# A change to a kernel

A Trainium2 kernel in raw Bass. Each change is traced through the code before it is run; then its result is given, and at the end why.

## The kernel

This version passes the check below. Parts that the changes do not touch are left out, as marked.

~~~python
import concourse.bass as bass
from concourse import mybir
from contextlib import ExitStack
INPUTS = ['x', 'src', 'dst', 'edge_attr_3', 'L0_gnn_W1', 'L0_gnn_b1', 'L0_gnn_W2',
          'L0_mix_Wq', 'L0_mix_Wk', 'L0_mix_Wv', 'L0_mix_Wo', 'L0_mix_bo', 'L0_mix_ln1_g', 'L0_mix_ln1_b',
          'L0_mix_W1', 'L0_mix_b1', 'L0_mix_W2', 'L0_mix_b2', 'L0_mix_ln2_g', 'L0_mix_ln2_b',
          'L0_ffn_gate_w', 'L0_ffn_gate_b', 'L0_ffn_w1', 'L0_ffn_b1', 'L0_ffn_w2', 'L0_ffn_b2',
          'L0_ffn_gamma', 'L0_ffn_beta']
def build(nc, x, src, dst, edge_attr, gnn_W1, gnn_b1, gnn_W2,
          Wq, Wk, Wv, Wo, bo, ln1_g, ln1_b, W1, b1, W2, b2, ln2_g, ln2_b,
          gate_w, gate_b, ew1, eb1, ew2, eb2, gamma, beta, out):
    f32, f32r, bf16, i32 = mybir.dt.float32, mybir.dt.float32r, mybir.dt.bfloat16, mybir.dt.int32
    ALU, ACT, AX = mybir.AluOpType, mybir.ActivationFunctionType, mybir.AxisListType
    ds = bass.ds
    N, D = x.shape
    T = 125
    NT = N // T
    GT = 5
    NG = NT // GT
# ... lines 20 to 29 left out
    ET = 125
# ... lines 31 to 41 left out
    EA = 3
    NE, F = ew1.shape[0], ew1.shape[2]
    NFE = F // 128
    SL = 128
    MT = (2 * N + NE * (SL - 1)) // SL
# ... lines 47 to 53 left out
    slot_in = dram("slot_in", (MT * SL, D), f32)
    slot_out = dram("slot_out", (MT * SL, D), f32)
    with ExitStack() as ctx:
        def sb(name, shape, dt=f32):
            return ctx.enter_context(nc.sbuf_tensor(name, shape, dt))
        def pb(name, shape, dt=f32):
            return ctx.enter_context(nc.psum_tensor(name, shape, dt))
        def sem(name):
            return ctx.enter_context(nc.semaphore(name))
        X = sb("X", [T, NT * D])
        agg = sb("agg", [T, NT * D])
# ... lines 65 to 83 left out
        hn = sb("hn", [T, GT, D])
        es = sb("es", [T, GT, D])
        qe = sb("qe", [T, GT, D])
        TT = sb("TT", [128, KD, GT * T])
        QT = sb("QT", [128, KD, GT * T])
        V5 = sb("V5", [T, GT, KD, 129])
        eT = sb("eT", [128, KD, GT * T])
        hid = sb("hid", [128, NF, GT * T])
        M_s = sb("M_s", [128, KD, D])
        st5 = sb("st5", [T, GT, 6])
        mv5 = sb("mv5", [T, GT, 2])
        std5 = sb("std5", [T, GT])
        mvA = sb("mvA", [T, NT, 2])
        stdA = sb("stdA", [T, NT])
        rstd_t = sb("rstd_t", [T, NT])
        st5b = sb("st5b", [T, GT, 6])
        mv5b = sb("mv5b", [T, GT, 2])
        std5b = sb("std5b", [T, GT])
        rs5b = sb("rs5b", [T, GT])
# ... lines 103 to 176 left out
        gam_s = sb("gam_s", [T, D])
        bet_s = sb("bet_s", [T, D])
# ... lines 179 to 196 left out
        ejf = sb("ejf", [1, MT])
        ej_row = sb("ej_row", [1, MT], i32)
        pos1f = sb("pos1f", [T, NT])
# ... lines 200 to 207 stand in the diff
        W2e = [W2_s[:, NFE * i:NFE * i + NFE, :] for i in range(2)] + [
            SC[:, 2 * KD * F + NFE * D * i:2 * KD * F + NFE * D * (i + 1)].rearrange("p (c d) -> p c d", d=D) for i in range(2)]
        b1e = [sb(f"b1e{i}", [128, NFE]) for i in range(XB)]
        b2e = [sb(f"b2e{i}", [128, D])[:, :] for i in range(2)] + [eT[:, i, 0:D] for i in range(2)]
        xs = [sb(f"xs{i}", [128, D])[:, :] for i in range(2)] + [TT[:, i, 0:D] for i in range(2)]
# ... lines 213 to 218 stand in the diff
        x_in = [sem(f"x_in{i}") for i in range(NG)]
        gw_in, par_in, dst_in, br_in, late_in = sem("gw_in"), sem("par_in"), sem("dst_in"), sem("br_in"), sem("late_in")
# ... lines 221 to 227 stand in the diff
        base_step, bc_ready, bc_cp = sem("base_step"), sem("bc_ready"), sem("bc_cp")
        t_step, t_idx, rows_in, t_cast, t_T, t_cp, a_split, rounds_done = (sem(n) for n in (
            "t_step", "t_idx", "rows_in", "t_cast", "t_T", "t_cp", "a_split", "rounds_done"))
        a_out = [sem(f"a_out{i}") for i in range(2)]
        st_ready, e_done, z_done, r_done, lo_done, oh_done, s_done, acc_done = (sem(n) for n in (
            "st_ready", "e_done", "z_done", "r_done", "lo_done", "oh_done", "s_done", "acc_done"))
        g_in = [sem(f"g_in{i}") for i in range(PG * ST)]
        at_in = [sem(f"at_in{i}") for i in range(PG)]
        settle_pool, settle_dve, settle_act, settle_pe = (sem(f"settle_{n}") for n in ("pool", "dve", "act", "pe"))
        lnc_done = sem("lnc_done")
        ring_full, ring_act, row_full, row_dve = (sem(n) for n in ("ring_full", "ring_act", "row_full", "row_dve"))
        hn_done = sem("hn_done")
        wA_in, wQ_in, wF_in = sem("wA_in"), sem("wQ_in"), sem("wF_in")
        a_stat, a_aggr, a_mv, a_std, a_rstd = (sem(n) for n in ("a_stat", "a_aggr", "a_mv", "a_std", "a_rstd"))
        b_stat, b_aggr, b_std, b_rstd = (sem(n) for n in ("b_stat", "b_aggr", "b_std", "b_rstd"))
        l_init, k_max, m_new, nb_done, cd_done, m_cp, corr_done = (sem(n) for n in (
            "l_init", "k_max", "m_new", "nb_done", "cd_done", "m_cp", "corr_done"))
        cn_done, rk_done = sem("cn_done"), sem("rk_done")
        q_max, q_exp, q_sum, q_rec, q_norm = (sem(n) for n in ("q_max", "q_exp", "q_sum", "q_rec", "q_norm"))
# ... lines 247 to 253 stand in the diff
            "fi_in", "f_u", "f_stat", "f_aggr", "f_std", "f_rstd", "f_n", "out_done", "fp_cp"))
        def tile(buf, t, n=1):
            return buf[:, ds(t * D, n * D)]
        RING_GA, RING_GB = 2 * GT + 4, 3 * GT + 2 * NF
        ROW_GA, ROW_GB = GT + 2, 3 * GT
        RING_A, RING_L = NT, NG * RING_GA + 1 + NG * RING_GB
# ... lines 260 to 262 left out
        HN_L = 3 * NT
# ... lines 264 to 268 left out
        RING_B, ROW_B = RING_M + 1, ROW_M + GT + KD
# ... lines 270 to 281 left out
        def pe_edges(ge, group, s, first=False):
# ... lines 283 to 293 left out
        def dve_low(ge, s):
            for k in range(2):
                nc.vector.wait_ge(r_done, ge * 2 + (k + 1))
                nc.vector.scalar_tensor_tensor(zl[:, k, :], z[:, k, :], 0.0, zr[:, s, k, :].bitcast(f32), ALU.max, ALU.subtract).then_inc(lo_done, 1)
        def dve_acc(ge, reg):
# ... lines 299 to 301 left out
            nc.vector.tensor_tensor(part, sum_bank[0:T, 0:D], part, ALU.add).then_inc(acc_done, 1)
# ... lines 303 to 309 left out
        def dve_edges(e, ge, group, s, first=False, last=False):
# ... lines 311 to 314 left out
            for k in range(2):
# ... lines 316 to 318 left out
                nc.vector.tensor_tensor(z[:, k, :], edge_bank[k][0:ET, :],
                                        G[:, ST * s + 2 * k:ST * s + 2 * k + 2, :].rearrange("p j d -> p (j d)"),
                                        ALU.add).then_inc(z_done, 1)
# ... lines 322 to 326 left out
        def pool_edges(r):
            def group(e, ge, s):
                nc.gpsimd.tensor_copy(stage[s][:, :], src_T[:, ds(e * (PG * ST), PG * ST)]).then_inc(st_ready, 1)
# ... lines 330 to 342 left out
        def sp_attr(ge, e, s, first=False):
# ... lines 344 to 366 left out
        def dve_tables_b(r):
# ... lines 368 to 372 left out
            rows = attr_rows.rearrange("p (c e a) -> p c a e", e=ET, a=EA)
# ... lines 374 to 434 left out
        def _(sp):
# ... lines 436 to 459 left out
            sp.dma_start(gw_s[:, :, :], gate_w.rearrange("(k p) e -> p k e", p=128)).then_inc(late_in, 16)
            sp.dma_start(gb_s[:, :], gate_b.unsqueeze(0).to_broadcast([T, NE])).then_inc(late_in, 16)
            sp.dma_start(gam_s[:, :], gamma.unsqueeze(0).to_broadcast([T, D])).then_inc(late_in, 16)
            sp.dma_start(bet_s[:, :], beta.unsqueeze(0).to_broadcast([T, D])).then_inc(late_in, 16)
# ... lines 464 to 468 left out
            for i in range(8):
                sp.dma_start(slot_in.rearrange("(a i p) d -> i p a d", i=8, p=128)[i],
                             zerob[:, :].unsqueeze(1).to_broadcast([128, MT // 8, D])).then_inc(slots_zero, 16)
# ... lines 472 to 488 left out
            with sp.Fori(0, NG) as g:
                for j in range(GT):
                    sp.wait_ge(row_dve, g * GT + j + 2)
                    sp.dma_start(P_d[ds((g * GT + j) * T, T), :], es[:, j, :]).then_inc(p_out[j], 16)
            sp.wait_ge(xcopied, NT + GT)
            sp.dma_start(xn_d.rearrange("(t p) d -> p t d", p=T), X[:, :].rearrange("p (t d) -> p t d", d=D)).then_inc(xn_out, 16)
# ... lines 495 to 516 left out
            with sp.Fori(EG_LAST + 1, NEG) as g:
# ... lines 518 to 520 left out
            with sp.Fori(0, NG) as g:
                sp.wait_ge(row_dve, g * (2 * GT) + ROW_C + 1)
                sp.dma_start(es[:, :, :], xn_d[ds(g * GT * T, GT * T), :].rearrange("(t p) d -> p t d", p=T)).then_inc(c_in, 16)
                sp.dma_start(qe[:, :, :], x[ds(g * GT * T, GT * T), :].rearrange("(t p) d -> p t d", p=T)).then_inc(c_in, 16)
            def store_tile(m, s):
                sp.dma_start(slot_out[ds(m * SL, SL), :], yo[s][:, :]).then_inc(yo_out[s], 16)
            def expert_tile(m, s, first=False):
                ex = sp.value_load(ej_row[0:1, ds(m, 1)], min_val=0, max_val=NE - 1)
                if not first:
                    sp.wait_ge(row_dve, m + (ROW_E + 2 - XB))
                    store_tile(m - XB, s % 2)
                load(xs[s], slot_in[ds(m * SL, SL), :], xs_in[s])
                load(W1e[s], ew1[ds(ex, 1)].rearrange("o (k p) f -> p (o k) f", p=128), w1_in[s])
                load(b1e[s][:, :], eb1[ds(ex, 1), :].rearrange("o (p c) -> p (o c)", c=NFE), w1_in[s])
# ... lines 535 to 541 stand in the diff
                for s in range(XB):
                    expert_tile(i * XB + s, s)
            for s in range(XB):
                sp.wait_ge(row_dve, MT + (ROW_E + 2 - XB + s))
# ... lines 546 to 553 stand in the diff
            for t, v in ((ident, 0.0), (identb, 0.0), (headmask, 1.0), (tri, 1.0)):
                pool.memset(t[:, :], v).then_inc(cdep, 1)
            pool.memset(ones[:, :], 1.0).then_inc(consts, 1)
            pool.memset(onesb[:, :], 1.0).then_inc(consts, 1)
            pool.memset(epsc[:, :], EPS).then_inc(consts, 1)
            pool.memset(V5[:, :, :, 128:129], 1.0).then_inc(consts, 1)
# ... lines 560 to 583 left out
            pool.memset(agg[:, :], 0.0).then_inc(consts, 1)
# ... lines 585 to 588 left out
            for q in range(4):
                for j in range(3):
                    for h in range(KD):
                        o = 32 * q + 9 * j
                        pool.tensor_copy(WS[:, h, q, o:o + 9].rearrange("p (i c) -> p i c", c=EA),
                                         wparts[:, j, h, 0:EA].unsqueeze(1).to_broadcast([128, 3, EA])).then_inc(ws_done, 1)
                        pool.tensor_copy(WS[:, h, q, 32 * q + 27 + j:32 * q + 28 + j], wparts[:, j, h, EA:EA + 1]).then_inc(ws_done, 1)
            for j in range(GT):
                pool.wait_ge(p_out[j], 16 * NG + 16)
            pool.wait_ge(t_cp, 5)
            pool_edges(0)
# ... lines 600 to 637 stand in the diff
            act.sem_inc(xcopied, GT)
            act.wait_ge(wT_T, 1)
            act.activation(W1T[:, :, :].rearrange("p k d -> p (k d)"), bank[6][:, :], ACT.Copy).then_inc(wT_cp, 1)
            for i in range(2):
                act.wait_ge(wT_T, 2 + i)
                act.activation(W2T[:, 2 * i:2 * i + 2, :].rearrange("p k d -> p (k d)"), bank[7 if i == 0 else 5][:, :], ACT.Copy).then_inc(wT_cp, 1)
            def std(to, var, s):
                act.activation(to, var, ACT.Sqrt, bias=epsc[0:T, :]).then_inc(s, 1)
# ... lines 646 to 649 left out
                                         bias=shift(k), scale=gain(k))
                ins.then_inc(ring_act, 1)
            def copy_tile(u, loc, to, w, parts=128):
# ... lines 653 to 661 stand in the diff
                    act.activation(tile(X, g * GT + j), hn[:, j, :], ACT.Copy).then_inc(xcopied, 1)
                    copy_tile(g * GT + j, j, TT[:, :, j * T:(j + 1) * T], T)
            act.wait_ge(ws_done, 49)
            act.activation(Wst[:, :], bank[5][:, :].bitcast(bf16), ACT.Copy).then_inc(wT_cp, 1)
# ... lines 666 to 674 left out
            with act.Fori(0, L) as l:
                act.wait_ge(ring_act, l * RING_L + (RING_A + 1))
                act.sem_inc(settle_act, 1)
                act.activation(lnc[:, :], lnp[:, ds(l * 8, 8)], ACT.Copy).then_inc(lnc_done, 1)
                act.activation(b1c[:, :], b1_s[:, ds(l * NF, NF)], ACT.Copy).then_inc(lnc_done, 1)
                act.wait_ge(lnc_done, l * 2 + 2)
                act.sem_inc(settle_act, 1)
                def ln_col(w, k):
                    return lnc[:, 2 * w + k:2 * w + k + 1]
                act.wait_ge(a_mv, l * NG + NG)
                std(stdA[:, :], mvA[:, :, 1], a_std)
                both(l * EG_L + EG_FIRST)
                def normalised(u, loc):
                    for j in range(GT):
                        features(u + j, loc + j, j, lambda k: ln_col(0, k), lambda k: ln_col(1, k))
# ... lines 690 to 704 left out
                def q_softmax(r, n):
                    act.wait_ge(row_dve, r + GT + 1)
                    act.sem_inc(settle_act, 1)
                    act.activation(qe[:, :, :], qe[:, :, :], ACT.Exp, scale=SCALE).then_inc(q_exp, 1)
# ... lines 709 to 713 left out
                def second(g, last=False):
                    n0, u0 = l * NT + g * GT, l * RING_L + g * RING_GB + (RING_A + RING_B)
# ... lines 716 to 719 left out
                    act.wait_ge(b_aggr, n0 + GT)
# ... lines 721 to 742 left out
            with act.Fori(EG_LAST, NEG) as e:
                both(e)
            more_rounds(act, act_tables, lambda r: both(r * NEG), lambda e, ge: both(ge), lambda r: both(r * NEG + (NEG - 1)))
            with act.Fori(0, NG) as g:
# ... lines 747 to 756 left out
                std(std5[:, :], mv5[:, :, 1], c_std)
                for j in range(GT):
                    act.wait_ge(hn_done, g * GT + (HN_C + j + 1))
                    copy_tile(pt0 + 2 * GT + j, 2 * GT + j, TT[:, :, j * T:(j + 1) * T], T)
                act.activation(tile(agg, g * GT, GT), hn[:, :, :].rearrange("p j d -> p (j d)"), ACT.Copy).then_inc(c_zcp, 1)
# ... lines 762 to 771 stand in the diff
            def hidden(u, s):
                act.wait_ge(ring_full, u + 1)
# ... lines 774 to 783 left out
            with act.Fori(0, MT // XB - 1) as i:
# ... lines 785 to 788 left out
            with act.Fori(0, NG) as g:
                act.wait_ge(f_aggr, g * GT + GT)
                std(std5b[:, :], mv5b[:, :, 1], f_std)
        @block.tensor
        def _(pe):
            pe.sem_inc(s_done, 2)
            pe.sem_inc(cn_done, 1)
# ... lines 796 to 819 left out
            def tile_T(u, loc, rows, parts=T):
                to = slot(u, loc)
# ... lines 822 to 824 left out
            def row(u, loc, products, cols=D, parts=T):
                to = row_slot(u, loc)
# ... lines 827 to 830 left out
            with pe.Fori(0, NG) as g:
                for j in range(GT):
                    pe.wait_ge(hn_done, g * GT + j + 1)
# ... lines 834 to 854 left out
            with pe.Fori(0, L) as l:
# ... lines 856 to 858 left out
                def normalised(h, u, loc):
                    for j in range(GT):
                        pe.wait_ge(hn_done, h + j + 1)
                        tile_T(u + j, loc + j, hn[:, j, :])
                normalised(l * HN_L + NT, l * RING_L + RING_A, 0)
                with pe.Fori(0, NG) as g:
# ... lines 865 to 867 left out
                    for pc, (a, b) in enumerate(PC):
                        for h in range(KD):
                            loc = 2 * pc + h
                            pe.wait_ge(ring_act, u0 + 1)
                            to = slot(u0 + loc, loc)
# ... lines 873 to 879 left out
                    for pc, (a, b) in enumerate(PC):
                        for j in range(a, b):
                            loc = 4 + j
                            pe.wait_ge(ring_act, u0 + (2 * pc + 3))
                            to = slot(u0 + loc, loc)
# ... lines 885 to 888 left out
                    for pc, (a, b) in enumerate(PC):
                        to = row_slot(r0 + GT + pc, GT + pc)
# ... lines 891 to 906 left out
                to = slot(uM, 0)
# ... lines 908 to 918 left out
                def second(g, last=False):
                    n0, h0 = l * NG + g, l * HN_L + g * (2 * GT) + (2 * NT + GT)
# ... lines 921 to 935 left out
                    for f in range(NF):
                        for pc, (a, b) in enumerate(PC):
                            loc = 2 * GT + 2 * f + pc
                            pe.wait_ge(ring_act, u0 + GT + b + 1)
                            to = slot(u0 + loc, loc)
# ... lines 941 to 961 left out
            def pe_first(r):
                pe.wait_ge(t_cp, r * 5 + 5)
                pe.sem_inc(settle_pe, 1)
# ... lines 965 to 969 left out
            pe.wait_ge(late_in, 64)
            with pe.Fori(0, NG) as g:
# ... lines 972 to 981 left out
                for j in range(GT):
                    pe.wait_ge(hn_done, g * GT + (HN_C + j + 1))
# ... lines 984 to 1009 left out
            def expert_tile(m, mi, s, first=False, last=False):
                u = m * 2 + (RING_E + 1)
                pe.wait_ge(ring_act, u + 1 if first else u)
# ... lines 1013 to 1015 left out
                if not first:
# ... lines 1017 to 1021 left out
            expert_tile(0, 0, 0, first=True)
            with pe.Fori(0, MT // XB - 1) as i:
# ... lines 1024 to 1030 left out
        @block.vector
        def _(dve):
            dve.sem_inc(z_done, 4)
# ... lines 1034 to 1040 stand in the diff
            for j in range(GT):
                dve.sem_inc(p_out[j], 16)
            chain = [0]
# ... lines 1044 to 1050 left out
            dve.tensor_reduce(hl[:, 0:EC], dt, AX.X, ALU.max)
            link(dve.tensor_reduce(hl[:, EC:2 * EC], dt, AX.X, ALU.min))
            link(dve.tensor_tensor(above, hl[:, :].unsqueeze(2).to_broadcast([EP, 2 * EC, NT - 1]),
                                   thr[:, :].unsqueeze(1).to_broadcast([EP, 2 * EC, NT - 1]), ALU.is_ge))
            link(dve.tensor_reduce(hlb[:, :], above, AX.X, ALU.add))
            link(dve.scalar_tensor_tensor(hlb[:, 0:EC], hlb[:, 0:EC], 1.0, hlb[:, EC:2 * EC], ALU.add, ALU.subtract))
            dve.tensor_tensor(spread, ident[0:EP, 0:EP].unsqueeze(1).to_broadcast([EP, 2 * EC, EP]),
                              hlb[:, :].unsqueeze(2).to_broadcast([EP, 2 * EC, EP]), ALU.mult).then_inc(bc_ready, 1)
# ... lines 1059 to 1063 left out
            dve.tensor_tensor(w4r[:, :, :], w4[:, :, :], wparts[:, 0, :, :], ALU.subtract).then_inc(wparts_done, 1)
# ... lines 1065 to 1067 left out
            dve.tensor_tensor(wparts[:, 2, :, :], w4r[:, :, :], wparts[:, 1, :, :], ALU.subtract).then_inc(wparts_done, 1)
# ... lines 1069 to 1071 left out
            dve.tensor_tensor(browr[:, :], browf[:, :], bparts[:, 0, :], ALU.subtract).then_inc(brp_done, 1)
# ... lines 1073 to 1075 left out
            dve.tensor_tensor(bparts[:, 2, :], browr[:, :], bparts[:, 1, :], ALU.subtract).then_inc(brp_done, 1)
# ... lines 1077 to 1081 left out
            link(dve.tensor_tensor_scan(cum[:, :], n_bc, n_bc, 0.0, ALU.add, ALU.max))
            dve.tensor_scalar(rjunk[:, :], thr2[:, :], cum[0:1, NS - 1:NS], None, ALU.is_lt, ALU.add, accum_out=rcnt[:, :])
            link(dve.tensor_tensor(junk, n_bc, cum[:, :], ALU.subtract))
            dve.tensor_copy(rounds_i[:, :], rcnt[:, :]).then_inc(rounds_done, 1)
            link(dve.tensor_tensor(junk, junk, lo_bc, ALU.add))
            dve.memset(dg[:, NS - 1:NS], 0.0)
            link(dve.tensor_tensor(dg[:, 0:NS - 1], junk[:, 1:NS], junk[:, 0:NS - 1], ALU.subtract))
            dve_tables_a(0)
            def aggregate(s_stat, s_aggr, n, st, mv):
                for j in range(GT):
                    dve.wait_ge(s_stat, n + j + 1)
                    dve.sem_inc(settle_dve, 1)
                    dve.bn_aggr(mv[:, j, :], st[:, j, :]).then_inc(s_aggr, 1)
            def stats(rows, s_stat, s_aggr, n, st, mv):
                dve.sem_inc(settle_dve, 1)
# ... lines 1097 to 1121 stand in the diff
                dve_edges(e * PG + s, group * PG + s, group, s, first=first, last=last)
            def both(e, group, first=False, last=False):
                for s in range(PG):
                    edges(e, group, s, first=first and s == 0, last=last and s == PG - 1)
            for e in range(EG_FIRST):
                both(e, e, first=e == 0)
            dve.wait_ge(xcopied, NT + GT)
            for i in range(2):
                dve.wait_ge(a_out[i], AC // 2 * 48)
# ... lines 1131 to 1137 stand in the diff
                both(l * EG_L + EG_FIRST, l * EG_L + EG_FIRST)
                dve.memset(ctxS[:, :, :], 0.0).then_inc(l_init, 1)
# ... lines 1140 to 1149 stand in the diff
                def first(g, after):
                    eg = l * EG_L + g + (EG_FIRST + EG_A)
                    u0, r0, q0 = l * RING_L + g * RING_GA + (RING_A + GT), l * ROW_L + g * ROW_GA + ROW_A, l * (2 * NG) + g * 2
                    for pc, (a, b) in enumerate(PC):
                        for h in range(KD):
                            loc = 2 * pc + h
                            dve.wait_ge(ring_full, u0 + loc + 1)
                            dve.reduce_max(pm[:, h:h + 1], RING[loc % 3][:, 0:(b - a) * T], axis=AX.X).then_inc(k_max, 1)
# ... lines 1158 to 1162 left out
                        dve.tensor_scalar(nb[:, pc, :], mN[:, :], -SCALE, None, ALU.mult).then_inc(nb_done, 1)
                        dve.wait_ge(nb_done, q0 + pc + 1)
                        dve.scalar_tensor_tensor(cdiff[:, pc, :], mO[:, :], SCALE, nb[:, pc, :], ALU.mult, ALU.add).then_inc(cd_done, 1)
                        dve.wait_ge(cd_done, q0 + pc + 1)
                        dve.tensor_copy(mO[:, :], mN[:, :]).then_inc(m_cp, 1)
                        for j in range(a, b):
                            dve.wait_ge(row_full, r0 + j + 1)
                            dve.tensor_copy(V5[:, j, :, 0:128], ROW[j % 2][0:T, 0:D].rearrange("p (k n) -> p k n", k=KD)).then_inc(row_dve, 1)
                    edges(eg, eg, 0)
                    dve.wait_ge(row_full, r0 + GT)
                    dve.sem_inc(settle_dve, 1)
# ... lines 1174 to 1189 left out
                def queries(r, rloc, n):
                    for j in range(GT):
                        q_ps = heads(ROW[(rloc + j) % 2][0:T, 0:D])
                        dve.wait_ge(row_full, r + j + 1)
                        dve.reduce_max(qm[:, j, :], q_ps, axis=AX.X).then_inc(q_max, 1)
                        dve.wait_ge(q_max, n * GT + j + 1)
                        dve.tensor_tensor(heads(qe[:, j, :]), q_ps, per_head(qm[:, j, :]), ALU.subtract).then_inc(row_dve, 1)
                def q_softmax(n):
                    dve.wait_ge(q_exp, n + 1)
                    dve.reduce_sum(qs[:, :, :].rearrange("p j h -> p (j h)"), all_heads, axis=AX.X).then_inc(q_sum, 1)
                    dve.wait_ge(q_sum, n + 1)
                    dve.reciprocal(qr[:, :, :], qs[:, :, :]).then_inc(q_rec, 1)
                    dve.wait_ge(q_rec, n + 1)
                    dve.tensor_tensor(all_heads, all_heads, qr[:, :, :].rearrange("p j h -> p (j h)").unsqueeze(2).to_broadcast([T, GT * H, DH]),
                                      ALU.mult).then_inc(q_norm, 1)
                rM, eM = l * ROW_L + (ROW_A + ROW_M), l * EG_L + (EG_FIRST + EG_M)
                dve.wait_ge(row_dve, rM + 1)
                dve.reciprocal(rk[:, :], ctxS[:, :, 128]).then_inc(rk_done, 1)
                dve.tensor_tensor(ctxN[:, :, :], ctxS[:, :, 0:128], headmask[:, :].unsqueeze(1).to_broadcast([128, KD, 128]),
                                  ALU.mult).then_inc(cn_done, 1)
# ... lines 1210 to 1214 left out
                for h in range(KD):
                    dve.wait_ge(row_full, rM + (GT + h + 1))
                    dve.tensor_scalar(M_s[:, h, :], ROW[(GT + h) % 2][:, 0:D], rk[:, h:h + 1], None, ALU.mult).then_inc(row_dve, 1)
                def second(g, last=False):
                    n0, lg = l * NT + g * GT, l * NG + g
# ... lines 1220 to 1224 left out
                    def with_stats(write, written, s_stat, s_aggr, n, st, mv):
                        def stat(j):
                            dve.wait_ge(row_dve, written(j))
                            dve.sem_inc(settle_dve, 1)
                            dve.bn_stats(st[:, j, :], tile(X, g * GT + j)).then_inc(s_stat, 1)
# ... lines 1230 to 1235 left out
                    def residual(j, loc):
                        dve.wait_ge(row_full, r0 + loc + 1)
                        dve.tensor_tensor(tile(X, g * GT + j), ROW[loc % 2][0:T, 0:D], tile(X, g * GT + j), ALU.add).then_inc(row_dve, 1)
                    with_stats(lambda j: residual(j, j), lambda j: r0 + j + 2, b_stat, b_aggr, n0, st5b, mv5b)
                    dve.wait_ge(b_std, lg + 1)
                    dve.reciprocal(rs5b[:, :], std5b[:, :]).then_inc(b_rstd, 1)
                    dve.wait_ge(b_rstd, lg + 1)
                    dve.wait_ge(b_aggr, n0 + GT)
                    for j in range(GT):
                        dve.tensor_scalar(hn[:, j, :], tile(X, g * GT + j), mv5b[:, j, 0:1], rs5b[:, j:j + 1],
                                          ALU.subtract, ALU.mult).then_inc(hn_done, 1)
                    step(0)
                    step(1)
                    if not last:
                        dve.wait_ge(ring_full, u0 + 2 * GT)
                        dve.sem_inc(settle_dve, 1)
                        normalised(g + 1)
# ... lines 1253 to 1258 left out
                    def output(j):
                        if j % 2:
                            step(6 + j // 2)
                        if j == 1 and not last:
# ... lines 1263 to 1269 stand in the diff
            for e in range(EG_LAST, NEG):
                both(e, e, last=e == NEG - 1)
            dve_acc(NPAIR - 1, block_of(NPAIR - 1))
# ... lines 1273 to 1279 left out
            more_rounds(dve, tables, lambda r: both(0, r * NEG, first=True), lambda e, ge: both(e, ge), dve_last)
            dve.wait_ge(late_in, 64)
            with dve.Fori(0, NG) as g:
                r0 = g * (2 * GT) + ROW_C
                dve.tensor_copy(hn[:, :, :].rearrange("p j d -> p (j d)"), tile(agg, g * GT, GT)).then_inc(c_agg, 1)
# ... lines 1285 to 1290 left out
                dve.reciprocal(rn[:, :], nrm[:, :]).then_inc(c_rn, 1)
                dve.wait_ge(c_rn, g * 2 + 2)
                dve.wait_ge(c_in, g * 32 + 32)
                for j in range(GT):
                    dve.scalar_tensor_tensor(HL[:, j, :], HL[:, j, :], rn[:, j:j + 1], qe[:, j, :], ALU.mult, ALU.add).then_inc(c_y, 1)
                for j in range(GT):
                    dve.wait_ge(c_y, g * (2 * GT) + j + 1)
                    dve.tensor_tensor(tile(X, g * GT + j), HL[:, j, :], tile(X, g * GT + j), ALU.add).then_inc(c_y, 1)
# ... lines 1299 to 1301 left out
                dve.reciprocal(rs5b[:, :], std5[:, :]).then_inc(c_rstd, 1)
                dve.wait_ge(c_rstd, g + 1)
                for j in range(GT):
                    dve.tensor_scalar(hn[:, j, :], tile(X, g * GT + j), mv5[:, j, 0:1], rs5b[:, j:j + 1],
                                      ALU.subtract, ALU.mult).then_inc(hn_done, 1)
                for j in range(GT):
                    dve.wait_ge(row_full, r0 + GT + j + 1)
                    dve.tensor_tensor(LG[:, ds((g * GT + j) * NE, NE)], ROW[(GT + j) % 2][0:T, 0:NE], gb_s[:, :], ALU.add).then_inc(row_dve, 1)
# ... lines 1310 to 1328 left out
            dve.tensor_tensor(e21[:, :], m2[:, :], m1[:, :], ALU.subtract).then_inc(r_mask, 1)
            dve.tensor_tensor(mask, sel1, sel2, ALU.add).then_inc(r_mask, 1)
# ... lines 1331 to 1340 left out
            then(dve.tensor_tensor(nge, cumt[:, NT - 1, :].unsqueeze(2).to_broadcast([T, NE, NT]),
                                   thr3[:, :].unsqueeze(1).to_broadcast([T, NE, NT]), ALU.is_gt))
            then(dve.tensor_reduce(te[:, :], nge, AX.X, ALU.add))
            then(dve.tensor_tensor_scan(ce[:, :], onee[:, 0:NE], te[:, :], 0.0, ALU.mult, ALU.add))
            then(dve.tensor_tensor(ste[:, :], ce[:, :], te[:, :], ALU.subtract))
            then(dve.tensor_scalar(ste[:, :], ste[:, :], float(SL), None, ALU.mult))
            then(dve.tensor_tensor(slotp, tiles3(RING[0]), cumt, ALU.add))
            then(dve.tensor_tensor(slotp, slotp, tot, ALU.subtract))
            then(dve.tensor_tensor(slotp, slotp, per_expert(ste[:, :]), ALU.add))
            for sel, posf, pos in ((sel1, pos1f, pos1), (sel2, pos2f, pos2)):
                then(dve.tensor_tensor(rtmp, sel, slotp, ALU.mult))
                then(dve.tensor_reduce(posf[:, :], rtmp, AX.X, ALU.add))
                dve.tensor_copy(pos[:, :], posf[:, :]).then_inc(r_pos, 1)
            then(dve.tensor_tensor(ejc, ce[0:1, :].unsqueeze(1).to_broadcast([1, MT, NE]),
                                   jt[0:1, :].unsqueeze(2).to_broadcast([1, MT, NE]), ALU.is_le))
            then(dve.tensor_reduce(ejf[:, :], ejc, AX.X, ALU.add))
            dve.tensor_scalar(ej_row[:, :], ejf[:, :], float(NE - 1), None, ALU.min).then_inc(r_pos, 1)
            with dve.Fori(0, MT // XB) as i:
                for s in range(XB):
                    dve.wait_ge(row_full, i * XB + (s + ROW_E + 1))
# ... lines 1361 to 1388 stand in the diff
    from concourse.bass_utils import run_bass_kernel_spmd
    nc = bacc.Bacc("TRN2", target_bir_lowering=False, num_devices=1)
# ... lines 1391 to 1399 left out
~~~

## The check

Each version is built for the chip and then run in the instruction-level simulator with its race detector on. The run must end, and the outputs must be finite and agree with the reference within bounds. A version can fail by a data race, a semaphore race, a deadlock, NaN or inf, wrong values, a read of memory that it has not written, or a refusal by the build. The simulator fills memory that was never written with NaN and refuses most reads of bytes that still belong to an earlier tile. The race detector takes semaphore waits and drains, with what follows from them, as order. Queue order serves between TensorE's matmuls and transposes, except in the row-tile case below; on another engine it does not order a compute instruction's write after an earlier compute instruction's read, whatever the distance. It also counts as data races, when nothing orders them, two engines on one PSUM bank and 32-partition quadrant, reads included; two matmuls from different row tiles of one tiling mode into one bank and quadrant; and two Pool instructions in which different Q7 cores both read or both write the same 16 partitions, the cores being counted from each operand's start partition. A wait on an engine's compute instruction covers its earlier compute instructions. Most reads of SBUF or PSUM bytes last written under another tensor's name are refused, padding included.

## Change 1, to the kernel above

~~~diff
--- before.py
+++ after.py
@@ -200,8 +200,8 @@
         pos2f = sb("pos2f", [T, NT])
         pos1 = sb("pos1", [T, NT], i32)
         pos2 = sb("pos2", [T, NT], i32)
-        ps1 = sb("ps1", [T, GT], i32)
-        ps2 = sb("ps2", [T, GT], i32)
+        ps1, ps2 = ([sb(f"ps{k}_{i}", [T, GT], i32) for i in range(2)] for k in (1, 2))
+        ZS = [hn, V5[:, :, :, :].rearrange("p j k n -> p (j k n)")[:, 0:GT * D].rearrange("p (j d) -> p j d", d=D)]
         XB = 4
         W1e = [W1_s[:, :, F * i:F * i + F] for i in range(2)] + [
             SC[:, KD * F * i:KD * F * (i + 1)].rearrange("p (k f) -> p k f", f=F) for i in range(2)]
@@ -213,6 +213,7 @@
         xT = [sb(f"xT{i}", [128, KD, SL]) for i in range(2)]
         hT = [QT[:, i, 0:NFE * SL].rearrange("p (c n) -> p c n", n=SL) for i in range(2)]
         yo = [sb(f"yo{i}", [128, D]) for i in range(2)]
+        fo = ZS[1]
         u5 = SC[0:T, 0:GT * D].rearrange("p (j d) -> p j d", d=D)
         zerob = yo[0]
         browf, browr = (xT[i][0:2 * L, :, :].rearrange("p k n -> p (k n)") for i in range(2))
@@ -221,7 +222,7 @@
         consts, cdep, wparts_done, ws_done, wT_T, wT_cp = (sem(n) for n in ("consts", "cdep", "wparts_done", "ws_done", "wT_T", "wT_cp"))
         brp_done, brow_out, brow_z = sem("brp_done"), sem("brow_out"), sem("brow_z")
         pid_done, r_mask = sem("pid_done"), sem("r_mask")
-        pstat, paggr, pstd, prstd, xcopied = (sem(n) for n in ("pstat", "paggr", "pstd", "prstd", "xcopied"))
+        pstat, paggr, p_mv, pstd, prstd, xcopied = (sem(n) for n in ("pstat", "paggr", "p_mv", "pstd", "prstd", "xcopied"))
         p_out = [sem(f"p_out{i}") for i in range(GT)]
         xn_out, arest_out, slots_zero = sem("xn_out"), sem("arest_out"), sem("slots_zero")
         zmade = sem("zmade")
@@ -247,7 +248,8 @@
         c_in, c_agg, c_ss, c_nrm, c_rn, c_y, c_stat, c_aggr, c_std, c_rstd, c_zcp = (sem(n) for n in (
             "c_in", "c_agg", "c_ss", "c_nrm", "c_rn", "c_y", "c_stat", "c_aggr", "c_std", "c_rstd", "c_zcp"))
         r_step, r_exp, r_rank, r_pos, r_thr = (sem(n) for n in ("r_step", "r_exp", "r_rank", "r_pos", "r_thr"))
-        zs_cp, zs_free, ps_cp, sc_out = sem("zs_cp"), sem("zs_free"), sem("ps_cp"), sem("sc_out")
+        xb_done, zs_cp, zs_free, ps_cp = sem("xb_done"), sem("zs_cp"), sem("zs_free"), sem("ps_cp")
+        sc_out = [sem(f"sc_out{i}") for i in range(2)]
         xs_in, w1_in, w2_in = ([sem(f"{n}_in{i}") for i in range(XB)] for n in ("xs", "w1", "w2"))
         yo_out = [sem(f"yo_out{i}") for i in range(2)]
         fi_in, f_u, f_stat, f_aggr, f_std, f_rstd, f_n, out_done, fp_cp = (sem(n) for n in (
@@ -535,7 +537,8 @@
                 load(W2e[s], ew2[ds(ex, 1)].rearrange("o (p c) d -> p (o c) d", c=NFE), w2_in[s])
                 load(b2e[s], eb2[ds(ex, 1), :].to_broadcast([128, D]), w2_in[s])
             sp.wait_ge(r_pos, 3)
-            sp.wait_ge(sc_out, 2 * NT * 16)
+            for s in range(2):
+                sp.wait_ge(sc_out[s], (NG + 1 - s) // 2 * (2 * GT * 16))
             for s in range(XB):
                 expert_tile(s, s, first=True)
             with sp.Fori(1, MT // XB) as i:
@@ -546,8 +549,8 @@
                 store_tile(MT - XB + s, s % 2)
             with sp.Fori(0, NG) as g:
                 for j in range(GT):
-                    sp.wait_ge(f_n, g * (4 * GT) + 4 * j + 4)
-                    sp.dma_start(out[ds((g * GT + j) * T, T), :], u5[:, j, :]).then_inc(out_done, 16)
+                    sp.wait_ge(f_n, g * (2 * GT) + (GT + j + 1))
+                    sp.dma_start(out[ds((g * GT + j) * T, T), :], fo[:, j, :]).then_inc(out_done, 16)
             sp.wait_ge(out_done, NT * 16 + 16)
         @block.gpsimd
         def _(pool):
@@ -600,38 +603,51 @@
             more_rounds(pool, pool_tables_a, pool_edges, None, lambda r: None)
             pool.wait_ge(r_pos, 2)
             pool.wait_ge(slots_zero, 8 * 16)
-            pool.sem_inc(zs_free, 1)
-            with pool.Fori(0, NG) as g:
-                pool.tensor_copy(ps1[:, :], pos1[:, ds(g * GT, GT)]).then_inc(ps_cp, 1)
-                pool.tensor_copy(ps2[:, :], pos2[:, ds(g * GT, GT)]).then_inc(ps_cp, 1)
-                v = pool.snap(g * 2 + 2)
+            pool.sem_inc(zs_free, 2)
+            def scatter(g, s, i=None, first=False):
+                for pos, to in ((pos1, ps1[s]), (pos2, ps2[s])):
+                    pool.tensor_copy(to[:, :], pos[:, ds(g * GT, GT)]).then_inc(ps_cp, 1)
+                v = pool.snap(g * 2 + 2) if not first else 2
                 pool.wait_ge(ps_cp, v)
                 pool.sem_inc(settle_pool, 1)
-                v = pool.snap(g + 1)
+                v = pool.snap(g + 1) if not first else 1
                 pool.wait_ge(zs_cp, v)
                 pool.sem_inc(settle_pool, 1)
                 for j in range(GT):
-                    for p in (ps1, ps2):
-                        pool.indirect_dma_start(slot_in[:, :], bass.IndirectOffsetOnAxis(ap=p[:, j:j + 1], axis=0),
-                                                hn[:, j, :], None).then_inc(sc_out, 16)
-                v = pool.snap(g * (2 * GT * 16) + 2 * GT * 16)
-                pool.wait_ge(sc_out, v)
-                pool.sem_inc(zs_free, 1)
+                    for to in (ps1[s], ps2[s]):
+                        pool.indirect_dma_start(slot_in[:, :], bass.IndirectOffsetOnAxis(ap=to[:, j:j + 1], axis=0),
+                                                ZS[s][:, j, :], None).then_inc(sc_out[s], 16)
+                if not first:
+                    v = pool.snap((i + 1) * (2 * GT * 16))
+                    pool.wait_ge(sc_out[1 - s], v)
+                    pool.sem_inc(zs_free, 1)
+            scatter(0, 0, first=True)
+            with pool.Fori(0, NG // 2) as i:
+                scatter(i * 2 + 1, 1, i)
+                scatter(i * 2 + 2, 0, i)
+            pool.wait_ge(late_in, 64)
+            pool.tensor_tensor(X[:, :].rearrange("p (t d) -> p t d", d=D), X[:, :].rearrange("p (t d) -> p t d", d=D),
+                               bet_s[:, :].unsqueeze(1).to_broadcast([T, NT, D]), ALU.add).then_inc(xb_done, 1)
+            for s in range(2):
+                pool.wait_ge(sc_out[s], (NG + 1 - s) // 2 * (2 * GT * 16))
             for s in range(2):
                 pool.wait_ge(yo_out[s], MT // 2 * 16 + 16)
             with pool.Fori(0, NG) as g:
-                v = pool.snap(g + 1)
-                pool.wait_ge(f_rstd, v)
+                v = pool.snap(g * (2 * GT) + 2)
+                pool.wait_ge(f_u, v)
                 pool.sem_inc(settle_pool, 1)
-                pool.tensor_copy(ps1[:, :], pos1[:, ds(g * GT, GT)]).then_inc(fp_cp, 1)
-                pool.tensor_copy(ps2[:, :], pos2[:, ds(g * GT, GT)]).then_inc(fp_cp, 1)
+                for pos, to in ((pos1, ps1[0]), (pos2, ps2[0])):
+                    pool.tensor_copy(to[:, :], pos[:, ds(g * GT, GT)]).then_inc(fp_cp, 1)
                 v = pool.snap(g * 2 + 2)
                 pool.wait_ge(fp_cp, v)
                 pool.sem_inc(settle_pool, 1)
                 for j in range(GT):
-                    for p, rows in ((ps1, es), (ps2, qe)):
+                    v = pool.snap(g * (2 * GT) + 2 * j + 2)
+                    pool.wait_ge(f_u, v)
+                    pool.sem_inc(settle_pool, 1)
+                    for to, rows in ((ps1[0], es), (ps2[0], qe)):
                         pool.indirect_dma_start(rows[:, j, :], None, slot_out[:, :],
-                                                bass.IndirectOffsetOnAxis(ap=p[:, j:j + 1], axis=0)).then_inc(fi_in, 16)
+                                                bass.IndirectOffsetOnAxis(ap=to[:, j:j + 1], axis=0)).then_inc(fi_in, 16)
         @block.scalar
         def _(act):
             act.sem_inc(ring_act, 1)
@@ -653,9 +669,9 @@
                 act.wait_ge(ring_full, u + 1)
                 act.activation(to, RING[loc % 3][0:parts, 0:256].rearrange("p (k n) -> p k n", k=KD)[:, :, 0:w], ACT.Copy).then_inc(ring_act, 1)
             act.wait_ge(consts, 16)
+            act.wait_ge(p_mv, NG)
+            std(stdA[:, :], mvA[:, :, 1], pstd)
             with act.Fori(0, NG) as g:
-                act.wait_ge(paggr, g * GT + GT)
-                std(std5[:, :], mv5[:, :, 1], pstd)
                 for j in range(GT):
                     act.wait_ge(hn_done, g * GT + j + 1)
                     act.sem_inc(settle_act, 1)
@@ -762,10 +778,14 @@
             act.wait_ge(r_mask, 1)
             act.activation(e21[:, :], e21[:, :], ACT.Exp).then_inc(r_exp, 1)
             act.wait_ge(c_zcp, NG)
-            with act.Fori(0, NG) as g:
+            def staged(g, s):
                 act.wait_ge(zs_free, g + 1)
                 act.sem_inc(settle_act, 1)
-                act.activation(hn[:, :, :].rearrange("p j d -> p (j d)"), tile(agg, g * GT, GT), ACT.Copy).then_inc(zs_cp, 1)
+                act.activation(ZS[s][:, :, :].rearrange("p j d -> p (j d)"), tile(agg, g * GT, GT), ACT.Copy).then_inc(zs_cp, 1)
+            with act.Fori(0, NG // 2) as i:
+                for s in range(2):
+                    staged(i * 2 + s, s)
+            staged(NG - 1, 0)
             def slots_T(u, s):
                 act.wait_ge(ring_full, u + 1)
                 act.activation(xT[s][:, :, :], RING[0][:, 0:KD * SL].rearrange("p (k n) -> p k n", k=KD), ACT.Copy).then_inc(ring_act, 1)
@@ -1034,7 +1054,7 @@
             dve.sem_inc(acc_done, 1)
             dve.sem_inc(lo_done, 2)
             dve.sem_inc(row_dve, 1)
-            dve.sem_inc(f_rstd, 1)
+            dve.sem_inc(f_u, 2 * GT)
             dve.sem_inc(out_done, 16)
             for i in range(2):
                 dve.sem_inc(yo_out[i], 16)
@@ -1097,25 +1117,36 @@
                 for j in range(GT):
                     dve.bn_stats(st[:, j, :], rows(j)).then_inc(s_stat, 1)
                 aggregate(s_stat, s_aggr, n, st, mv)
-            def keep_stats(g, l):
-                dve.wait_ge(a_aggr, l * NT + g * GT + GT)
-                dve.sem_inc(settle_dve, 1)
-                dve.tensor_copy(mvA[:, ds(g * GT, GT), :], mv5[:, :, :]).then_inc(a_mv, 1)
             for g in range(NG):
                 dve.wait_ge(x_in[g], 16)
+            def keep_stats(g, n, s_aggr, s_mv):
+                dve.wait_ge(s_aggr, n + GT)
+                dve.sem_inc(settle_dve, 1)
+                dve.tensor_copy(mvA[:, ds(g * GT, GT), :], mv5[:, :, :]).then_inc(s_mv, 1)
             with dve.Fori(0, NG) as g:
                 stats(lambda j: tile(X, g * GT + j), pstat, paggr, g * GT, st5, mv5)
-                dve.wait_ge(pstd, g + 1)
-                dve.reciprocal(rs5b[:, :], std5[:, :]).then_inc(prstd, 1)
-                dve.wait_ge(prstd, g + 1)
-                for j in range(GT):
-                    dve.wait_ge(xcopied, g * GT + j + 1)
-                    dve.tensor_scalar(hn[:, j, :], tile(X, g * GT + j), mv5[:, j, 0:1], rs5b[:, j:j + 1],
+                keep_stats(g, g * GT, paggr, p_mv)
+            dve.wait_ge(pstd, 1)
+            dve.reciprocal(rstd_t[:, :], stdA[:, :]).then_inc(prstd, 1)
+            dve.wait_ge(prstd, 1)
+            dve.sem_inc(settle_dve, 1)
+            def normalised(g):
+                for j in range(GT):
+                    dve.tensor_scalar(hn[:, j, :], tile(X, g * GT + j), mvA[:, ds(g * GT + j, 1), 0], rstd_t[:, ds(g * GT + j, 1)],
                                       ALU.subtract, ALU.mult).then_inc(hn_done, 1)
-                for j in range(GT):
+            def projections(g, js):
+                for j in js:
                     dve.wait_ge(row_full, g * GT + j + 1)
                     dve.wait_ge(p_out[j], g * 16 + 16)
                     dve.tensor_copy(es[:, j, :], ROW[j % 2][0:T, 0:D]).then_inc(row_dve, 1)
+            normalised(0)
+            with dve.Fori(0, NG - 1) as g:
+                projections(g, (0, 1))
+                dve.wait_ge(xcopied, g * GT + 2 * GT)
+                dve.sem_inc(settle_dve, 1)
+                normalised(g + 1)
+                projections(g, (2, 3, 4))
+            projections(NG - 1, range(GT))
             dve_tables_b(0)
             dve.wait_ge(t_cp, 5)
             def edges(e, group, s, first=False, last=False):
@@ -1131,7 +1162,7 @@
             dve.wait_ge(xn_out, 16)
             with dve.Fori(0, NG) as g:
                 stats(lambda j: tile(X, g * GT + j), a_stat, a_aggr, g * GT, st5, mv5)
-                keep_stats(g, 0)
+                keep_stats(g, g * GT, a_aggr, a_mv)
             with dve.Fori(0, L) as l:
                 dve.wait_ge(a_std, l + 1)
                 dve.reciprocal(rstd_t[:, :], stdA[:, :]).then_inc(a_rstd, 1)
@@ -1140,10 +1171,6 @@
                 dve.memset(mO[:, :], LOW).then_inc(l_init, 1)
                 dve.wait_ge(a_rstd, l + 1)
                 dve.sem_inc(settle_dve, 1)
-                def normalised(g):
-                    for j in range(GT):
-                        dve.tensor_scalar(hn[:, j, :], tile(X, g * GT + j), mvA[:, ds(g * GT + j, 1), 0], rstd_t[:, ds(g * GT + j, 1)],
-                                          ALU.subtract, ALU.mult).then_inc(hn_done, 1)
                 normalised(0)
                 dve.wait_ge(l_init, l * 2 + 2)
                 dve.sem_inc(settle_dve, 1)
@@ -1263,7 +1290,7 @@
                             q_softmax(lg + 1)
                         residual(j, rF + j)
                     with_stats(output, lambda j: r0 + rF + j + 2, a_stat, a_aggr, n0 + NT, st5, mv5)
-                    keep_stats(g, l + 1)
+                    keep_stats(g, n0 + NT, a_aggr, a_mv)
                 with dve.Fori(0, NG - 1) as g:
                     second(g)
                 second(NG - 1, last=True)
@@ -1361,28 +1388,27 @@
                     dve.wait_ge(w2_in[s], i * 32 + 32)
                     dve.wait_ge(yo_out[s % 2], i * (XB // 2 * 16) + (s // 2 * 16 + 16))
                     dve.tensor_tensor(yo[s % 2][:, :], ROW[s % 2][:, 0:D], b2e[s], ALU.add).then_inc(row_dve, 1)
+            dve.wait_ge(xb_done, 1)
             with dve.Fori(0, NG) as g:
                 dve.wait_ge(fi_in, g * (2 * GT * 16) + 2 * GT * 16)
-                dve.wait_ge(out_done, g * (GT * 16) + 16)
                 for j in range(GT):
                     dve.scalar_tensor_tensor(u5[:, j, :], es[:, j, :], w1t[:, ds(g * GT + j, 1)], tile(agg, g * GT + j), ALU.mult, ALU.add).then_inc(f_u, 1)
-                for j in range(GT):
-                    dve.wait_ge(f_u, g * (2 * GT) + j + 1)
+                    dve.wait_ge(f_u, g * (2 * GT) + 2 * GT + 2 * j + 1)
+                    dve.sem_inc(settle_dve, 1)
                     dve.scalar_tensor_tensor(u5[:, j, :], qe[:, j, :], w2t[:, ds(g * GT + j, 1)], u5[:, j, :], ALU.mult, ALU.add).then_inc(f_u, 1)
-                dve.wait_ge(f_u, g * (2 * GT) + 2 * GT)
+                dve.wait_ge(f_u, g * (2 * GT) + 4 * GT)
                 stats(lambda j: u5[:, j, :], f_stat, f_aggr, g * GT, st5b, mv5b)
                 dve.wait_ge(f_std, g + 1)
                 dve.reciprocal(rs5b[:, :], std5b[:, :]).then_inc(f_rstd, 1)
-                dve.wait_ge(f_rstd, g + 2)
+                dve.wait_ge(f_rstd, g + 1)
                 dve.wait_ge(f_aggr, g * GT + GT)
-                for j in range(GT):
-                    dve.tensor_scalar(u5[:, j, :], u5[:, j, :], mv5b[:, j, 0:1], rs5b[:, j:j + 1], ALU.subtract, ALU.mult).then_inc(f_n, 1)
-                    dve.wait_ge(f_n, g * (4 * GT) + 4 * j + 1)
-                    dve.tensor_tensor(u5[:, j, :], u5[:, j, :], gam_s[:, :], ALU.mult).then_inc(f_n, 1)
-                    dve.wait_ge(f_n, g * (4 * GT) + 4 * j + 2)
-                    dve.tensor_tensor(u5[:, j, :], u5[:, j, :], bet_s[:, :], ALU.add).then_inc(f_n, 1)
-                    dve.wait_ge(f_n, g * (4 * GT) + 4 * j + 3)
-                    dve.tensor_tensor(u5[:, j, :], u5[:, j, :], tile(X, g * GT + j), ALU.add).then_inc(f_n, 1)
+                dve.wait_ge(out_done, g * (GT * 16) + 16)
+                for j in range(GT):
+                    dve.scalar_tensor_tensor(u5[:, j, :], u5[:, j, :], mv5b[:, j, 0:1], gam_s[:, :], ALU.subtract, ALU.mult).then_inc(f_n, 1)
+                for j in range(GT):
+                    dve.wait_ge(f_n, g * (2 * GT) + j + 1)
+                    dve.sem_inc(settle_dve, 1)
+                    dve.scalar_tensor_tensor(fo[:, j, :], u5[:, j, :], rs5b[:, j:j + 1], tile(X, g * GT + j), ALU.mult, ALU.add).then_inc(f_n, 1)
 def kernel(**inputs):
     import numpy as np
     import concourse.bacc as bacc
~~~

### Trace

1. Diff in order.
- `ps1`, `ps2` become pairs; `ZS = [hn, V5 view]`; `fo = ZS[1]`.
- Semaphores: new `p_mv` and `xb_done`; `sc_out` becomes two.
- SP: final `sc_out` waits split in two; stores read `fo`, on `f_n` counts of 2·GT per group.
- Pool: `scatter` double-buffered; X += `bet_s`; gathers wait on `f_u` per j instead of on `f_rstd`.
- ACT: one `std(stdA…)` for the prologue; `staged` alternates hn and V5.
- DVE: `f_u` is seeded with 10 in place of `f_rstd`'s 1; prologue statistics are collected first and `projections` is split around `normalised(g + 1)`; the last loop is fused and its `out_done` wait moves down.

2. V5 view. `[T, GT, KD, 129]` with KD = 2 (D = 256 as the RING copies use it) gives 1290 columns per partition, and 0:1280 fits. The tensor's name stays V5, so no foreign-name read arises. Could ACT's `staged(1, 1)` overtake PE reads of V5? It waits `zs_free` 2, which Pool posts after `r_pos` 2. DVE posts that after consuming later PE rows through `row_full`, so the attention reads are over.

3. Scatter counts. `zs_free` starts at 2, which admits `staged(0)` (needs 1) and `staged(1)` (needs 2).
- `scatter(1, 1, 0)` waits `sc_out[0]` ≥ 160, exactly scatter 0's ten DMAs, and raises `zs_free` to 3 for `staged(2)`.
- `scatter(2, 0, 0)` waits `sc_out[1]` ≥ 160 and raises it to 4.
- `scatter(3, 1, 1)` waits `sc_out[0]` ≥ 320, from scatters 0 and 2.

Scatter 4 has not been issued at that point, so no later DMA can fill the count. The last `staged(NG-1, 0)` needs NG, and scatter NG-2 brings it there.

4. Index tiles. `scatter(2)` rewrites `ps1[0]` after scatter 1's body waited for scatter 0's DMAs. `ps_cp` is awaited at 2g+2, both copies. The code as a whole relies on NG being odd; N comes from `x.shape`, whose value is not printed, so that stays unjudged.

5. `X += bet_s` on Pool. Both operands are SBUF, start at partition 0 and are legal on GpSimd. `late_in` 64 is all four loads. DVE's X updates precede `r_pos`, and DVE's final reads sit behind `dve.wait_ge(xb_done, 1)`. Closed.

6. Prologue. `keep_stats` copies `mv5` into `mvA`; the next `bn_aggr` overwrites `mv5` after waiting `pstat`, whose `bn_stats` is later on the same engine than the copy, so the copy is covered. ACT's `stdA` waits `p_mv` NG; the reciprocal waits `pstd` 1. The old `std5` path is gone with its waits.

7. Is hn safe in `normalised(g + 1)`? `xcopied` ≥ 5g+10 means 5 seeded plus 5(g+1), so ACT's copy of hn[:, 4] is done. In ACT order, `copy_tile` for j = 0..3 precedes that copy, so PE has transposed hn[:, 0..3]. PE's read of hn[:, 4] must be covered by `row_full` 5g+2, which holds if all transposes precede the rows. PE lines 834 on are left out, so this stays open and carries no verdict.

8. Could the split deadlock? X copy j = 4 needs `hn_done`, already posted, and the ring copy of j = 3. PE's rows 0 and 1 are released by `projections(g, (0, 1))`. Row 4 needs row 2 drained, which comes after `xcopied`, but X copy 4 does not need row 4. No cycle shows.

9. Final loop, gathers. After group g-1, op pair j leaves `f_u` at 10 + 10(g-1) + 2j + 2 = 10g+2j+2, exactly what Pool awaits before overwriting es/qe[:, j]. `ps1[0]` is rewritten after `f_u` 10g+2; DVE reached that only after `fi_in` 160g, so all older gathers have landed. DVE's inner wait 10g+11+2j is the first op of pair j, and 10g+20 is the whole group. Counts agree.

10. Final loop, `f_n`. First-pass ops bring 10g+1..10g+5, fo ops 10g+6..10g+10. SP waits 10g+6+j for fo[:, j]. `out_done` 80g+16 stands before fo is rewritten, with 16 seeded. Values: (u − mean)·gamma·rstd + (X + beta), equal to the old formula. `f_rstd` lost its seed and its wait became g+1, consistent.

11. u5 reuse across trips. The removed `dve.wait_ge(out_done, g * (GT * 16) + 16)` at the loop head used to hold u5's next write behind the previous group's last op and its store. What orders it now? Trip 0 ends with fo j = 0..4, each reading `u5[:, j, :]`, with waits `f_n` ≥ 1..5. Those counts are met by first-pass ops alone, so no wait observes fo 0 (`f_n` 6).

Trip 1 then begins with `dve.wait_ge(fi_in, 320)` and at once writes `u5[:, 0, :]`. Does `fi_in` 320 imply fo 0? Its gathers follow Pool waits `f_u` ≥ 12, 14, 16, 18, 20, the last being the second op of j = 4 in trip 0. All of those precede the statistics and the fo ops. `xb_done` is long past.

So fo 0's read of u5[:, 0] in trip 0 and the write of u5[:, 0] in trip 1 share only the DVE queue. Queue order on that engine is not counted for a write after an earlier read.

12. Is the overlap wider? For j = 1 the write follows `wait_ge(f_u, 10g+11)`, met only by the trip's own first op, which is later in the queue than all fo ops; that wait covers them. `mv5b` and `rs5b` are rewritten behind `f_stat`, `f_aggr` and `f_std` of the new trip, also covered. Only u5[:, 0] is exposed, on every trip from the second on.

13. Could something else close it? `out_done` now comes after statistics, hence after the write. SP does wait on `f_n` 6, but its result returns to DVE only through that late `out_done` wait. `settle_dve` is only incremented; no printed DVE wait reads it. The Trainium skill's Vector engine page says a same-engine read-after-write is unsafe without a semaphore and describes the per-op DRAIN as a start gap, not a visibility fence, so the gap is no substitute for a counted wait.

14. Weighing. Scatter, X and gather changes close on their counts; hn[:, 4] depends on unseen lines. The u5[:, 0] write after the unawaited fo read follows from printed lines on every schedule with NG ≥ 2. Deadlock, NaN and wrong values have no printed path. The forecast is a data race on u5 reported by the detector.

Verdict before the run: it fails with a data race (chance of passing: 22 in 100).

### Result

The version failed with a data race.

~~~text
RaceCondition: Single-core race (core 0)
WRITE(hid) without proper synchronization with prior op READ(hid) which is DVE instruction #3557, but this WRITE is only synchronized with DVE instructions through #3556.
Prior Instruction I-9416 : DVE TensorScalarPtr out=[dt.float32@V5_set:[[1290, 125], [1, 256]]] in=[dt.float32@hid_set:[[5000, 125], [1, 256]], dt.float32@rs5b_set:[[5, 125], [1, 1]], dt.float32@X_set:R[DVE_tmp_9417][[6400, 125], [1, 256]]] op0=AluOpType.mult reverse0=False op1=AluOpType.add reverse1=False apply_transpose=False is_tensor_scalar_addr=False is_scalar_tensor_tensor=True is_tensor_tensor_scan=False negate_second_output=False  update:S[f_n]++1
Current Instruction I-9268 : DVE TensorScalarPtr out=[dt.float32@hid_set:[[5000, 125], [1, 256]]] in=[dt.float32@es_set:[[1280, 125], [1, 256]], dt.float32@w1t_set:R[DVE_tmp_9273][[25, 125], [1, 1]], dt.float32@agg_set:R[DVE_tmp_9279][[6400, 125], [1, 256]]] op0=AluOpType.mult reverse0=False op1=AluOpType.add reverse1=False apply_transpose=False is_tensor_scalar_addr=False is_scalar_tensor_tensor=True is_tensor_tensor_scan=False negate_second_output=False  update:S[f_u]++1
~~~

## Trying a fix

Step 11 found it: the message's DVE #3557 is fo 0's read of `u5[:, 0, :]`, printed as `hid`; I-9268 is the next trip's first write, ordered only through #3556, the last first-pass op. A counted `f_n` wait after the fo ops must close each trip.

~~~diff
--- before.py
+++ after.py
@@ -1410,4 +1410,6 @@
                     dve.sem_inc(settle_dve, 1)
                     dve.scalar_tensor_tensor(fo[:, j, :], u5[:, j, :], rs5b[:, j:j + 1], tile(X, g * GT + j), ALU.mult, ALU.add).then_inc(f_n, 1)
+                dve.wait_ge(f_n, g * (2 * GT) + 2 * GT)
+                dve.sem_inc(settle_dve, 1)
 def kernel(**inputs):
     import numpy as np
~~~

Trip g posts ten `f_n` increments, so the count 10g+10 covers all five fo ops before the next trip writes `u5[:, 0, :]`. The increments come from DVE instructions already issued, so the wait cannot deadlock, and later increments follow it. No storage is added. The main risk is a second fault near the end that the first one hid; the counts recomputed for `fi_in`, `f_u` and `out_done` show none. Chance of passing: 88 in 100.

The patched version passed the check.

The run confirms that a counted `f_n` wait closes the race and that no second fault was hidden behind it; the patched version was not run on a chip. The patch cures the fault. "must close each trip" is too strong: a wait for `g * (2 * GT)` at the head, before the first write, would order the same pair. The wait placed covers all five fo operations, though 10g+6 would do.

## Why change 1 failed

The deciding rule is the checker's: VectorE queue order does not order a write after an earlier read. In the earlier passing kernel `dve.wait_ge(out_done, g * (GT * 16) + 16)` stood at the trip's head. It put the new write behind the old group's stores, which SP issued only after their `f_n` counts.

On a chip, four fo operations lie between read and write on a queue the Trainium skill calls strict FIFO; its measured stale cases are reads after writes. Likely only the checker objects; not run.

The trace in hindsight. The forecast was right, and steps 11 and 12 decided it: the pair that step 11 names is the one reported, and the narrowing to `u5[:, 0]` holds, because a wait that only the trip's own first operation can meet covers every DVE instruction before that operation, the fo operations included.

Step 13 leaned on a read-after-write warning although the pair is a write after a read; the checker's rule decides it. Step 4's open parity is settled by the message: X rows of 6400 give NT = 25, hence NG = 5, odd. Step 7 rested on left-out PE lines; those hunks are unchanged in the patched version, which passed, so the check found nothing there.

To carry over. When a wait at a loop's head is moved below the first write of the trip, list every buffer it guarded, and check for each that something before its next write covers the previous trip's last read of it, such as a wait on that read's own count or, for a compute instruction's read, a wait on the count of a later compute instruction on the same engine or an explicit drain, directly or through other engines' waits.
